# A change to a kernel

A Trainium2 kernel in raw Bass. Each change is traced through the code before it is run; then its result is given, and at the end why.

## The inputs

The reference program's inputs, by name, type and shape:

~~~text
x: float32 [3125, 128]
src: int32 [103125]
dst: int32 [103125]
edge_type_8: int32 [103125]
edge_weight: float32 [103125]
L0_gnn_V: float32 [4, 128, 128]
L0_gnn_w_comp: float32 [8, 4]
L0_gnn_loop_w: float32 [128, 128]
L0_gnn_bias: float32 [128]
L0_gnn_ffn_w: float32 [128, 128]
L0_gnn_ffn_b: float32 [128]
L0_gnn_ln_g: float32 [128]
L0_gnn_ln_b: float32 [128]
L1_gnn_Wq1: float32 [128, 128]
L1_gnn_bq1: float32 [128]
L1_gnn_Wk1: float32 [128, 128]
L1_gnn_bk1: float32 [128]
L1_gnn_Wv1: float32 [128, 128]
L1_gnn_bv1: float32 [128]
L1_gnn_Ws1: float32 [128, 128]
L1_gnn_bs1: float32 [128]
L1_gnn_Wq2: float32 [128, 128]
L1_gnn_bq2: float32 [128]
L1_gnn_Wk2: float32 [128, 128]
L1_gnn_bk2: float32 [128]
L1_gnn_Wv2: float32 [128, 128]
L1_gnn_bv2: float32 [128]
L1_gnn_Ws2: float32 [128, 128]
L1_gnn_bs2: float32 [128]
~~~

## The kernel

This version passes the check below. Parts that the changes do not touch are left out, as marked.

~~~python
from contextlib import ExitStack
import concourse.bass as bass
from concourse import mybir
F32 = mybir.dt.float32
BF16 = mybir.dt.bfloat16
I32 = mybir.dt.int32
U32 = mybir.dt.uint32
ALU = mybir.AluOpType
ACT = mybir.ActivationFunctionType
AX = mybir.AxisListType
NODES, EDGES, D = 3125, 103125, 128
RELS, BASES = 8, 4
HEADS, HD = 2, 64
T = 25
R = NODES // T
EC = EDGES // R
SLOTS = 64
COLS = 34
PAD = COLS * 128
# ... lines 20 to 29 left out
class Steps:
    def __init__(self, eng, sem, done=0):
        self.eng, self.sem, self.done = eng, sem, done
    def __call__(self, ins):
        ins.then_inc(self.sem, 1)
        self.done = self.done + 1
        self.eng.wait_ge(self.sem, self.done)
def is_int(t):
    return isinstance(t, int)
def inside(t):
    return not is_int(t) or 0 <= t < T
def half(t, par):
    if is_int(t):
        return t // 2
    return (t - par) // 2
def wait(eng, sem, value):
    if not is_int(value) or value > 0:
        eng.wait_ge(sem, value)
def build(nc, a, out):
    ctx = ExitStack()
    with ctx:
        ctx.enter_context(nc.allow_non_contiguous_dma(reason="small transposed rows"))
        def dram(name, shape, dt):
            return nc.dram_tensor(name, shape, dt, kind="Internal").ap()
        m = {
# ... lines 55 to 58 left out
            "x1": dram("x1", (NODES, D), F32),
            "bias": dram("bias", (T, 128, NODES), F32),
        }
        kept = ExitStack()
        with kept:
            def sb(name, shape, dt):
                return kept.enter_context(nc.sbuf_tensor(name, shape, dt))
            m["eye"] = sb("eye", [128, 128], F32)
            m["ones"] = sb("ones", [128, 128], F32)
            m["xT"] = sb("xT", [128, NODES], F32)
            m["ps"] = [kept.enter_context(nc.psum_tensor(f"ps{i}", [128, 512], F32)) for i in range(8)]
            m["loop_w"], m["loop_bias"] = sb("loop_w", [128, D + 1], F32), sb("loop_bias", [1, D + 1], F32)
            m["ffnT"], m["ffn_b"] = sb("ffnT", [D, D], F32), sb("ffn_b", [1, D], F32)
            m["ln_g"], m["ln_b"] = sb("ln_g", [R, D], F32), sb("ln_b", [R, D], F32)
            for layer in (1, 2):
                for c in "qvs":
                    m[f"W{c}{layer}"] = sb(f"W{c}{layer}", [D, D], F32)
                m[f"Wk{layer}"] = sb(f"Wk{layer}", [D, HEADS, 2, HD], F32)
                m[f"bq{layer}"], m[f"bk{layer}"] = sb(f"bq{layer}", [D, 1], F32), sb(f"bk{layer}", [D, HEADS], F32)
                m[f"bv{layer}"], m[f"bs{layer}"] = sb(f"bv{layer}", [1, D], F32), sb(f"bs{layer}", [1, D], F32)
            with ExitStack() as first:
# ... lines 80 to 86 stand in the diff
                m["iota"] = sb1("iota", [128, 128], F32)
# ... lines 88 to 97 stand in the diff
def prepare(nc, a, m):
    ctx = ExitStack()
    with ctx:
        def sb(name, shape, dt):
            return ctx.enter_context(nc.sbuf_tensor(name, shape, dt))
        def sem(name):
            return ctx.enter_context(nc.semaphore(name))
        x, xT, eye, ones, ps = m["x"], m["xT"], m["eye"], m["ones"], m["ps"]
        V = sb("V", [128, BASES, D], F32)
        comp = sb("comp", [128, RELS * BASES], F32)
        W = sb("W", [128, RELS, D], F32)
        rows = sb("rel_rows", [128, 2, RELS, D], F32)
# ... lines 110 to 122 left out
        f_in, f_ps, f_ok = sem("f_in"), sem("f_ps"), sem("f_ok")
        count = sb("count", [R, T + 4], F32)
# ... lines 125 to 127 left out
        pad_rec = sb("pad_rec", [128, COLS, 3], F32)
        pad_src = sb("pad_src", [128, COLS, 2], F32)
        x_in, v_in, w_in, e_in, n_in = sem("x_in"), sem("v_in"), sem("w_in"), sem("e_in"), sem("n_in")
        const, dve, sent = sem("const"), sem("dve_p"), sem("sent")
        xt_ps, xt_ok, w_ok = sem("xt_ps"), sem("xt_ok"), sem("w_ok")
        rel_ps, rel_a = sem("rel_ps"), sem("rel_a")
        rel_out = [sem("rel_out0"), sem("rel_out1")]
        rec_ok, src_ok, pad_ok, cnt_ok, cnt_ps = sem("rec_ok"), sem("src_ok"), sem("pad_ok"), sem("cnt_ok"), sem("cnt_ps")
        block = ctx.enter_context(nc.Block())
        groups = [(g, min(4, T - g)) for g in range(0, T, 4)]
        def load_constants(sp):
            def load(to, src):
                sp.dma_start(to, src).then_inc(w_in, 16)
# ... lines 141 to 143 left out
            load(m["ffn_b"][:, :], a["L0_gnn_ffn_b"].rearrange("(a n) -> a n", a=1))
            load(m["ln_g"][:, :], a["L0_gnn_ln_g"].partition_broadcast(R))
            load(m["ln_b"][:, :], a["L0_gnn_ln_b"].partition_broadcast(R))
# ... lines 147 to 157 left out
        def _(sp):
# ... lines 159 to 168 left out
            for t in range(T):
                n = min(128, NODES - 128 * t)
                sp.wait_ge(rel_a, t + 1)
                sp.dma_start(table[128 * t:128 * t + n], rows[0:n, t % 2]).then_inc(rel_out[t % 2], 16)
# ... lines 173 to 176 left out
        def _(pool):
            nc.gpsimd.iota(m["iota"][:, :], pattern=[[1, 128]], base=0, channel_multiplier=0,
                           allow_small_or_imprecise_dtypes=True).then_inc(const, 1)
            nc.gpsimd.memset(ones[:, :], 1.0).then_inc(const, 1)
# ... lines 181 to 192 left out
        def _(pe):
# ... lines 194 to 203 left out
            for t in range(T):
# ... lines 205 to 207 left out
                for h in range(2):
                    last = nc.tensor.matmul(ps[4 + 2 * (t % 2) + h][0:n, :], xT[:, 128 * t:128 * t + n],
# ... lines 210 to 212 left out
            nc.tensor.transpose(ps[3][:, 0:D], ffn[:, :], eye[:, :]).then_inc(f_ps, 1)
            pe.wait_ge(cnt_ok, 1)
            nc.tensor.matmul(ps[2][:, 0:T + 4], ones[0:R, 0:128], count[:, :], start=True, stop=True).then_inc(cnt_ps, 1)
        @block.scalar
        def _(act):
            for n, (g, k) in enumerate(groups):
                act.wait_ge(xt_ps, n + 1)
                nc.scalar.copy(xT[:, g * R:(g + k) * R], ps[n % 2][:, 0:k * R]).then_inc(xt_ok, 1)
            for t in range(T):
# ... lines 222 to 225 left out
                for h in range(2):
                    last = nc.scalar.copy(rows[0:n, t % 2, 4 * h:4 * h + 4, :],
# ... lines 228 to 230 left out
            nc.scalar.copy(m["ffnT"][:, :], ps[3][:, 0:D]).then_inc(f_ok, 1)
        @block.vector
        def _(v):
            then = Steps(v, dve)
            V_ = nc.vector
            V_.memset(pad_rec[:, :, :], 0.0)
            V_.memset(count[:, :], 0.0)
# ... lines 238 to 241 left out
            for r in range(RELS):
                V_.tensor_scalar(W[:, r, :], V[:, 0, :], comp[:, BASES * r:BASES * r + 1], None, ALU.mult)
            then(V_.memset(bad[:, :], 0.0))
            for b in range(1, BASES):
                for r in range(RELS):
                    last = V_.scalar_tensor_tensor(W[:, r, :], V[:, b, :], comp[:, BASES * r + b:BASES * r + b + 1],
                                                   W[:, r, :], ALU.mult, ALU.add)
# ... lines 249 to 254 left out
            for t in range(1, T + 1):
                then(V_.tensor_scalar(junk[:, :], df[:, 0:EC], float(R * t), None, ALU.is_lt, ALU.add, accum_out=count[:, t:t + 1]))
            then(V_.tensor_tensor(junk[:, :], df[:, 0:EC], df[:, 1:EC + 1], ALU.is_gt))
            then(V_.tensor_reduce(count[:, T + 2:T + 3], junk[:, :], AX.X, ALU.add))
            then(V_.tensor_tensor(junk[:, :], df[:, 0:EC], df[:, SLOTS:EC + SLOTS], ALU.is_equal))
            V_.tensor_reduce(count[:, T + 3:T + 4], junk[:, :], AX.X, ALU.add).then_inc(cnt_ok, 1)
# ... lines 261 to 263 left out
            V_.scalar_tensor_tensor(rec[:, :, 0], tf[:, :], float(NODES), sf[:, :], ALU.mult, ALU.add)
            V_.tensor_copy(rec[:, :, 1], df[:, 0:EC])
            V_.tensor_copy(rec[:, :, 2], wf[:, :]).then_inc(rec_ok, 1)
            then(V_.tensor_scalar(cf[:, :], sf[:, :], 1.0 / R, -0.496, ALU.mult, ALU.add))
# ... lines 268 to 270 left out
            V_.scalar_tensor_tensor(srcs[:, :, 0], cf[:, :], -float(R), sf[:, :], ALU.mult, ALU.add).then_inc(src_ok, 1)
# ... lines 272 to 275 left out
            then(V_.tensor_tensor(sizes[:, :], m["starts"][0:1, 1:T + 1], m["starts"][0:1, 0:T], ALU.subtract))
            then(V_.tensor_scalar(sizes[:, :], sizes[:, :], float(PAD), None, ALU.is_gt))
            then(V_.tensor_reduce(large[:, :], sizes[:, :], AX.X, ALU.add))
            then(V_.tensor_tensor(bad[:, 0:1], bad[:, 0:1], bad[:, 1:2], ALU.add))
            then(V_.tensor_tensor(bad[:, 0:1], bad[:, 0:1], large[:, :], ALU.add))
            then(V_.tensor_scalar(m["flag"][:, :], bad[:, 0:1], 0.0, None, ALU.is_gt))
def message(nc, a, m):
    ctx = ExitStack()
    with ctx:
        def sb(name, shape, dt):
# ... lines 286 to 292 stand in the diff
        rel = [sb(f"rel_at{i}", [128, COLS], U32) for i in range(2)]
        ell = [sb(f"slots{i}", [128, SLOTS * 2], F32) for i in range(2)]
        eidx = [sb(f"slots_at{i}", [128, 1], U32) for i in range(2)]
        deg = [sb(f"degree{i}", [128, 1], F32) for i in range(2)]
        xt = [sb(f"xT_tile{i}", [128, R], F32) for i in range(2)]
        start = sb("tile_start", [128, 1], F32)
# ... lines 299 to 312 left out
        psA, psS, psC, psT, psK = ps[0:2], ps[2], ps[3:5], ps[5:7], ps[7]
        const, dve, gps = sem("m_const"), sem("dve_m"), sem("pool_m")
        rel_ok, hot_ok, scaled = sem("rel_ok"), sem("hot_ok"), sem("scaled")
        win_in = [sem("win_in0"), sem("win_in1")]
        g_in = [sem("g_in0"), sem("g_in1")]
        ell_in = [sem("ell_in0"), sem("ell_in1")]
        out_ok = [sem("bias_out0"), sem("bias_out1")]
        xt_ok, agg, deg_ok, st_ok, eidx_ok = sem("xt_ok_m"), sem("agg"), sem("deg_ok"), sem("st_ok"), sem("eidx_ok")
# ... lines 321 to 329 stand in the diff
            settled = Steps(pool, gps, 1)
            def settle():
                pool.wait_ge(gps, settled.done)
# ... lines 333 to 338 stand in the diff
                                    base=0, pattern=[[1, 128]], channel_multiplier=-1).then_inc(const, 1)
            def slots(u, par):
                pool.wait_ge(eidx_ok, u + 1)
                if not is_int(u) or u >= 2:
                    pool.wait_ge(codes_ok, u - 1)
# ... lines 344 to 349 stand in the diff
                    pool.wait_ge(rel_ok, t + 1)
                    if not is_int(t) or t >= 2:
                        pool.wait_ge(agg, t - 1)
                    settle()
# ... lines 354 to 364 stand in the diff
                at = sp.value_load(m["start_rows"][0:1, bass.ds(t, 1)], min_val=0, max_val=EDGES)
                if not is_int(t) or t >= 2:
                    sp.wait_ge(hot_ok, t - 1)
                    sp.wait_ge(scaled, t - 1)
                sp.dma_start(win[par][:, :], m["records"][bass.ds(at, PAD), :].rearrange("(p n) c -> p (n c)", p=128)).then_inc(win_in[par], 16)
            window(0, 0)
            sp.wait_ge(const, 2)
            def step(t, par):
# ... lines 373 to 390 stand in the diff
            V.memset(tiny[:, :], 1.0e-37)
            V.memset(bias[0][96:128, :], 0.0)
            V.memset(bias[1][96:128, :], 0.0)
            V.tensor_copy(iob[:, :], iota[:, :])
            V.engine_nop().then_inc(const, 1)
            V.tensor_copy(nodes[:, :], iota[:, 0:R]).then_inc(dve, 1)
            v_.wait_ge(dve, 1)
            v_.wait_ge(const, 2)
            def rows_at(t, par):
                v_.wait_ge(win_in[par], (half(t, par) + 1) * 16)
                if not is_int(t) or t >= 2:
                    v_.wait_ge(g_in[par], half(t, par) * (16 * COLS))
                V.tensor_copy(rel[par][:, :], win[par].rearrange("p (j c) -> p j c", c=3)[:, :, 0]).then_inc(rel_ok, 1)
            def main(t, par, then):
                v_.wait_ge(win_in[par], (half(t, par) + 1) * 16)
                w3 = win[par].rearrange("p (j c) -> p j c", c=3)
                if not is_int(t) or t >= 2:
                    v_.wait_ge(agg, t - 1)
                V.tensor_tensor(A[:, par, :, :], nodes[:, :].unsqueeze(1).to_broadcast([128, COLS, R]),
                                w3[:, :, 1:2].to_broadcast([128, COLS, R]), ALU.is_equal).then_inc(hot_ok, 1)
                v_.wait_ge(hot_ok, t + 1)
                then(V.tensor_scalar_add(nodes[:, :], nodes[:, :], float(R)))
            def onehots(v, par, then):
                v_.wait_ge(ell_in[par], (half(v, par) + 1) * 16)
                wait(v_, codes_ok, v)
                then(V.tensor_scalar(off[:, :], iota[:, 0:SLOTS], deg[par][:, :], -512.0, ALU.is_ge, ALU.mult))
                slot = ell[par].rearrange("p (s c) -> p c s", c=2)
                for k in range(2):
                    last = V.tensor_tensor(codes[:, k, :, :], slot[:, k:k + 1, :].to_broadcast([128, 2, SLOTS]),
                                           off[:, :].unsqueeze(1).to_broadcast([128, 2, SLOTS]), ALU.add)
                then(last)
                V.tensor_scalar_add(codes[:, 1, 1, :], codes[:, 1, 1, :], float(T)).then_inc(codes_ok, 1)
                v_.wait_ge(codes_ps, v + 1)
                wait(v_, lh_ok, v)
                for q in range(2):
                    rows = slice(64 * q, 64 * (q + 1))
                    last = V.tensor_copy(codesT[rows, :, :], psK[rows, 0:256].rearrange("p (k q n) -> p k q n", k=2, q=2)[:, :, q, :])
                then(last)
                if not is_int(v) or v >= 1:
                    v_.wait_ge(c_ps, v * CH)
                V.tensor_tensor(L[:, :, :], iob[:, 0:R].unsqueeze(1).to_broadcast([128, PAIRS, R]),
                                codesT[:, 0, 0:PAIRS].unsqueeze(2).to_broadcast([128, PAIRS, R]), ALU.is_equal)
                V.tensor_tensor(H[:, :, :], iob[:, 0:2 * T].unsqueeze(1).to_broadcast([128, PAIRS, 2 * T]),
# ... lines 434 to 440 stand in the diff
                v_.wait_ge(deg_ok, u + 1)
                v_.wait_ge(st_ok, u + 1)
                if not is_int(u) or u >= 2:
                    v_.wait_ge(ell_in[par], half(u, par) * 16)
                V.tensor_scalar(eidx[par][:, :], psS[:, 0:1], start[:, :], None, ALU.add).then_inc(eidx_ok, 1)
            def bias_rows(v, par, then):
                if not is_int(v) or v >= 2:
                    v_.wait_ge(out_ok[par], half(v, par) * 16)
                for j in range(CH):
                    n = v * CH + j
                    row = bias[par][0:R, CW * j:CW * j + cw[j]]
                    v_.wait_ge(ln_ok, n + 1)
# ... lines 453 to 459 stand in the diff
                    onehots(t - 2, par, then)
                if inside(t):
                    main(t, par, then)
                if inside(t - 1):
# ... lines 464 to 473 stand in the diff
            def step(t, par):
# ... lines 475 to 480 stand in the diff
                                                    codes[:, k].rearrange("p q s -> p (q s)"),
                                                    eye[:, PAIRS * q:PAIRS * q + 64], start=True, stop=True)
                    last.then_inc(codes_ps, 1)
                if inside(u):
                    pe.wait_ge(xt_ok, u + 1)
                    if not is_int(u) or u >= 2:
                        pe.wait_ge(deg_ok, u - 1)
                    acc = psA[1 - par][0:R, 0:D + 1]
                    nc.tensor.matmul(acc, xt[1 - par][:, :], loopw[:, :], start=True, stop=False)
                    nc.tensor.matmul(acc, ones[0:1, 0:R], lbias[:, :], start=False, stop=False)
                    pe.wait_ge(hot_ok, u + 1)
                    pe.wait_ge(scaled, u + 1)
                    for j in range(COLS):
# ... lines 494 to 499 stand in the diff
                    for j in range(CH):
                        if not is_int(v) or v * CH + j >= 2:
                            pe.wait_ge(c_ok, v * CH + j - 1)
                        for i in range(pairs[j]):
                            p = 10 * j + i
                            last = nc.tensor.matmul(psC[(par + j) % 2][0:R, 2 * T * i:2 * T * (i + 1)], L[:, p, :], H[:, p, :],
# ... lines 506 to 511 stand in the diff
                            pe.wait_ge(ln_ok, v * CH + j - 1)
                            pe.wait_ge(masked, v * CH + j - 1)
# ... lines 514 to 520 stand in the diff
                v, u, up = t - 2, t - 1, 1 - par
                if inside(u):
                    if not is_int(u) or u >= 2:
                        act.wait_ge(agg, u - 1)
                    nc.scalar.copy(xt[up][:, :], xT[:, bass.ds(u * R, R)]).then_inc(xt_ok, 1)
                    act.wait_ge(g_in[up], (half(u, up) + 1) * (16 * COLS))
                    for j in range(COLS):
                        last = nc.scalar.mul(G[:, up, j, 0:D], G[:, up, j, 0:D], win[up][:, 3 * j + 2:3 * j + 3])
                    last.then_inc(scaled, 1)
                if inside(v):
                    if not is_int(v) or v >= 1:
                        act.wait_ge(t_ps, v * CH)
                    for j in range(CH):
                        act.wait_ge(c_ps, v * CH + j + 1)
                        k = pairs[j]
                        for q in range(2):
                            src = psC[(par + j) % 2][0:R, 0:2 * T * k].rearrange("p (i q c) -> p i q c", i=k, q=2)[:, :, q, :]
# ... lines 538 to 543 stand in the diff
                        if not is_int(v) or n >= 2:
# ... lines 545 to 552 stand in the diff
        def sb(name, shape, dt):
            return ctx.enter_context(nc.sbuf_tensor(f"{name}_any", shape, dt))
        def sem(name):
            return ctx.enter_context(nc.semaphore(f"{name}_any"))
        h, xT, ones, iota, ps = (m[k] for k in ("h", "xT", "ones", "iota", "ps"))
        edges = sb("edges", [128, BLOCKS, 3], F32)
        lohi = sb("lohi", [128, BLOCKS, 2], F32)
# ... lines 560 to 572 left out
        rows = sb("bias_rows", [128, NODES], F32)
# ... lines 574 to 576 left out
        z = {n: sem(n) for n in names}
# ... lines 578 to 582 left out
        def _(sp):
# ... lines 584 to 586 left out
            with sp.Fori(0, BLOCKS) as b:
                sp.wait_ge(z["g_in"], (b + 1) * 16)
                sp.dma_start(m["messages"][bass.ds(b, 1), :, :].rearrange("a p f -> (a p) f"), G[:, :]).then_inc(z["stored"], 16)
            sp.wait_ge(z["stored"], 16 * (BLOCKS + 1))
            with sp.Fori(0, T) as t:
                with sp.Fori(0, BLOCKS) as b:
                    sp.wait_ge(z["summed"], t * SUMS + b + 1)
                    sp.dma_start(G[:, :], m["messages"][bass.ds(b, 1), :, :].rearrange("a p f -> (a p) f")).then_inc(z["m_in"], 16)
                sp.wait_ge(z["dve"], 1 + (t + 1) * CHAIN)
                sp.dma_start(m["bias"][bass.ds(t, 1), :, :].rearrange("a p n -> (a p) n"), rows[:, :]).then_inc(z["bias_out"], 16)
            sp.wait_ge(z["bias_out"], 16 * (T + 1))
        @block.gpsimd
        def _(pool):
            nc.gpsimd.iota(every[:, :], pattern=[[1, NODES]], base=0, channel_multiplier=0,
                           allow_small_or_imprecise_dtypes=True).then_inc(z["iota_ok"], 1)
            nc.gpsimd.memset(spare[:, :], 0.0).then_inc(z["settled"], 1)
            with pool.Fori(0, BLOCKS) as b:
                pool.wait_ge(z["at_ok"], b + 1)
                pool.wait_ge(z["settled"], b + 1)
                nc.gpsimd.tensor_tensor(spare[:, :], spare[:, :], spare[:, :], ALU.add).then_inc(z["settled"], 1)
                nc.gpsimd.indirect_dma_start(out=G[:, :], out_offset=None, in_=m["rel_table"],
                                             in_offset=bass.IndirectOffsetOnAxis(ap=at[:, :], axis=0)).then_inc(z["g_in"], 16)
        @block.scalar
        def _(act):
            with act.Fori(0, T) as t:
                act.wait_ge(z["dve"], 1 + t * CHAIN)
                nc.scalar.copy(xt[:, :], xT[:, bass.ds(t * R, R)]).then_inc(z["xt_ok"], 1)
# ... lines 614 to 618 left out
        def _(pe):
            pe.wait_ge(z["e_in"], 32)
            with pe.Fori(0, T) as t:
# ... lines 622 to 624 left out
                nc.tensor.matmul(ps[CH][0:R, 0:D], ones[0:1, 0:R], lbias[:, :], start=False, stop=False)
# ... lines 626 to 639 left out
        def _(v):
# ... lines 641 to 643 left out
            V.memset(rows[96:128, :], 0.0)
            V.tensor_copy(nodes[:, :], iota[:, 0:R])
            v.wait_ge(z["e_in"], 32)
            v.wait_ge(z["iota_ok"], 1)
            V.scalar_tensor_tensor(srcs[:, :, 0], lohi[:, :, 1], float(R), lohi[:, :, 0], ALU.mult, ALU.add).then_inc(z["dve"], 1)
# ... lines 649 to 651 left out
            with v.Fori(0, BLOCKS) as b:
                v.wait_ge(z["stored"], (b + 1) * 16)
                V.tensor_copy(at[:, :], edges[:, bass.ds(b, 1), 0:1].rearrange("p a c -> p (a c)")).then_inc(z["at_ok"], 1)
            with v.Fori(0, T) as t:
                with v.Fori(0, BLOCKS) as b:
                    then = Steps(v, z["dve"], 1 + t * CHAIN + b * 4)
                    v.wait_ge(z["summed"], t * SUMS + b + 1)
                    V.tensor_copy(cur[:, 0:3], edges[:, bass.ds(b, 1), :].rearrange("p a c -> p (a c)"))
                    then(V.tensor_copy(cur[:, 3:4], srcs[:, bass.ds(b, 1), :].rearrange("p a c -> p (a c)")))
# ... lines 661 to 664 left out
                    then(V.tensor_scalar(G[:, :], G[:, :], cur[:, 2:3], None, ALU.mult))
                then = Steps(v, z["dve"], 1 + t * CHAIN + 4 * BLOCKS)
                v.wait_ge(z["summed"], (t + 1) * SUMS)
                v.wait_ge(z["ln_ok"], t + 1)
                v.wait_ge(z["bias_out"], 16 * (t + 1))
                V.tensor_scalar_max(h[:, bass.ds(t, 1), :].rearrange("p a f -> p (a f)"), ps[CH][0:R, 0:D], 0.0)
                for j in range(CH):
                    last = V.tensor_scalar(rows[0:R, CW * j:CW * j + cw[j]], ps[j][0:R, 0:cw[j]], 0.0, NEG, ALU.is_equal, ALU.mult)
# ... lines 673 to 685 stand in the diff
    with ctx:
        def sb(name, shape, dt):
            return ctx.enter_context(nc.sbuf_tensor(name, shape, dt))
        def sem(name):
            return ctx.enter_context(nc.semaphore(name))
        x, xT, h, eye, ones, ps = m["x"], m["xT"], m["h"], m["eye"], m["ones"], m["ps"]
        ffnT, ffnb, gain, shift = m["ffnT"], m["ffn_b"], m["ln_g"], m["ln_b"]
        hT = [sb(f"hT{i}", [D, 4 * R], F32) for i in range(2)]
        y = sb("y_rows", [R, T, D], F32)
        shifted = sb("x_shifted", [R, T, D], F32)
        stats = [sb(f"stats{i}", [R, T, 6], F32) for i in range(2)]
        mean = [sb(f"mean{i}", [R, T, 2], F32) for i in range(2)]
        rstd = [sb(f"rstd{i}", [R, T, 1], F32) for i in range(2)]
        half_power = sb("minus_half", [R, 4, 1], F32)
        dve, h_ps, h_ok, y_ps, y_ok, x_ok, t_ps, t_ok, asked, rooted, half_ok, shift_ok, kept = (
            sem("f_" + n) for n in ("dve", "h_ps", "h_ok", "y_ps", "y_ok", "x_ok", "t_ps", "t_ok", "asked", "rooted",
                                    "half_ok", "shift_ok", "kept"))
# ... lines 703 to 708 left out
        def _(sp):
            for n, (g, k) in enumerate(groups):
                sp.wait_ge(x_ok, n + 1)
                sp.dma_start(m["x1"].rearrange("(t p) f -> p t f", p=R)[:, g:g + k, :], x[:, g:g + k, :]).then_inc(kept, 16)
            sp.wait_ge(kept, 16 * N)
        @block.gpsimd
        def _(pool):
            nc.gpsimd.memset(half_power[:, :, :], -0.5).then_inc(half_ok, 1)
            pool.wait_ge(half_ok, 1)
            for i, (which, n) in enumerate(powers):
                g, k = groups[n]
                if which == 0:
                    nc.gpsimd.tensor_tensor(shifted[:, g:g + k, :], x[:, g:g + k, :],
                                            shift[:, :].unsqueeze(1).to_broadcast([R, k, D]), ALU.add).then_inc(shift_ok, 1)
                pool.wait_ge(asked, i + 1)
                r = rstd[which][:, g:g + k, :]
                nc.gpsimd.tensor_tensor(r, r, half_power[:, 0:k, :], ALU.pow).then_inc(rooted, 1)
        @block.tensor
        def _(pe):
            def turn_h(n):
                g, k = groups[n]
                if n >= 2:
                    pe.wait_ge(h_ok, n - 1)
                for i in range(k):
                    last = nc.tensor.transpose(ps[n % 2][:, i * R:(i + 1) * R], h[:, g + i, :], eye[0:R, 0:R])
                last.then_inc(h_ps, 1)
            def turn_x(n):
                g, k = groups[n]
                pe.wait_ge(x_ok, n + 1)
                if n >= 2:
                    pe.wait_ge(t_ok, n - 1)
                for i in range(k):
                    last = nc.tensor.transpose(ps[4 + n % 2][:, i * R:(i + 1) * R], x[:, g + i, :], eye[0:R, 0:R])
                last.then_inc(t_ps, 1)
            turn_h(0)
            for n, (g, k) in enumerate(groups):
                if n + 1 < N:
                    turn_h(n + 1)
                pe.wait_ge(h_ok, n + 1)
                if n >= 2:
                    pe.wait_ge(y_ok, n - 1)
                for i in range(k):
                    to = ps[2 + n % 2][0:R, i * D:(i + 1) * D]
                    nc.tensor.matmul(to, ones[0:1, 0:R], ffnb[:, :], start=True, stop=False)
                    last = nc.tensor.matmul(to, hT[n % 2][:, i * R:(i + 1) * R], ffnT[:, :], start=False, stop=True)
                last.then_inc(y_ps, 1)
# ... lines 755 to 759 left out
        def _(act):
            def turn(n):
                g, k = groups[n]
                act.wait_ge(t_ps, n + 1)
                nc.scalar.copy(xT[:, g * R:(g + k) * R], ps[4 + n % 2][:, 0:k * R]).then_inc(t_ok, 1)
            for n, (g, k) in enumerate(groups):
                act.wait_ge(h_ps, n + 1)
                if n >= 2:
                    act.wait_ge(y_ps, n - 1)
                nc.scalar.copy(hT[n % 2][:, 0:k * R], ps[n % 2][:, 0:k * R]).then_inc(h_ok, 1)
# ... lines 770 to 774 left out
        def _(v):
            then = Steps(v, dve)
            V = nc.vector
            def moments(rows, which, n, eps):
                g, k = groups[n]
                for i in range(k):
                    last = V.bn_stats(stats[which][:, g + i, :], rows[:, g + i, :])
                then(last)
                for i in range(k):
                    last = V.bn_aggr(mean[which][:, g + i, :], stats[which][:, g + i, :])
                then(last)
                V.tensor_scalar_add(rstd[which][:, g:g + k, :], mean[which][:, g:g + k, 1:2], eps).then_inc(asked, 1)
            for stage, n in stages:
                g, k = groups[n]
                if stage > 0:
                    v.wait_ge(rooted, powers.index((stage - 1, n)) + 1)
                if stage == 0:
                    v.wait_ge(y_ps, n + 1)
                    V.tensor_tensor(y[:, g:g + k, :], ps[2 + n % 2][0:R, 0:k * D].rearrange("p (t f) -> p t f", f=D),
                                    x[:, g:g + k, :], ALU.add).then_inc(y_ok, 1)
                    v.wait_ge(y_ok, n + 1)
# ... lines 796 to 805 left out
                else:
                    for i in range(g, g + k):
                        last = V.tensor_scalar(x[:, i, :], y[:, i, :], mean[1][:, i, 0:1], rstd[1][:, i, :], ALU.subtract, ALU.mult)
                    last.then_inc(x_ok, 1)
def norm_rows(V, then, to, rows, stats, mean, rstd, k, eps, asked, root, spare=None):
    for i in range(k):
        last = V.bn_stats(stats[:, i, :], rows[:, i, :])
    then(last)
    if spare is not None:
        V.memset(spare, 0.0).then_inc(then.sem, 1)
        then.done = then.done + 1
    for i in range(k):
        last = V.bn_aggr(mean[:, i, :], stats[:, i, :])
    then(last)
    V.tensor_scalar_add(rstd[:, 0:k, :], mean[:, 0:k, 1:2], eps).then_inc(asked, 1)
    root()
    for i in range(k):
        last = V.tensor_scalar(to[:, i, :], rows[:, i, :], mean[:, i, 0:1], rstd[:, i, :], ALU.subtract, ALU.mult)
    return last
def conv(nc, a, m, layer, out):
    ctx = ExitStack()
    with ctx:
        def sb(name, shape, dt):
            return ctx.enter_context(nc.sbuf_tensor(f"{name}_l{layer}", shape, dt))
        def sem(name):
            return ctx.enter_context(nc.semaphore(f"{name}_l{layer}"))
        eye, ones, ps = m["eye"], m["ones"], m["ps"]
# ... lines 833 to 846 left out
        S = [sb(f"scores{i}", [R, HEADS, NODES], F32) for i in range(2)]
# ... lines 848 to 852 left out
        rows = [sb(f"rows{i}", [R, 1, D], F32) for i in range(2)]
# ... lines 854 to 856 left out
        stats, mean, rstd = sb("stats", [R, 1, 6], F32), sb("mean", [R, 1, 2], F32), sb("rstd", [R, 1, 1], F32)
        half_power = sb("minus_half", [R, 1, 1], F32)
        spare, spare2 = sb("spare", [R, 1], F32), sb("spare2", [R, 1], F32)
# ... lines 860 to 863 left out
        z = {n: sem(n) for n in names}
        b_in = [sem("b_in0"), sem("b_in1")]
        x_in = [sem("x_rows_in0"), sem("x_rows_in1")]
        out_ok = [sem("rows_out0"), sem("rows_out1")]
        groups = [(g, min(4, T - g)) for g in range(0, T, 4)]
        cw = widths()
        psS, psT, psO = ps[0:4], ps[4:6], ps[6:8]
# ... lines 871 to 879 left out
        def chunk_out(eng, u, i):
            if i in ON_V:
                wait(eng, z["pt"], u * len(ON_V) + (on_v[i] + 1))
            else:
                wait(eng, z["pa_ok"], u * (NT - len(ON_V)) + (i - on_v[i] + 1))
        @block.sync
        def _(sp):
            def step(t, par):
                if inside(t):
                    if not is_int(t) or t >= 2:
                        sp.wait_ge(z["masked"], (t - 1) * NT)
                    sp.dma_start(bias[par][:, :], m["bias"][bass.ds(t, 1), :, :].rearrange("a p n -> (a p) n")).then_inc(b_in[par], 16)
                if layer == 2 and inside(t):
                    if not is_int(t) or t >= 2:
                        sp.wait_ge(z["asked"], t - 1)
                    sp.dma_start(x_old[par][:, 0, :], m["x1"][bass.ds(t * R, R), :]).then_inc(x_in[par], 16)
                if layer == 2 and inside(t - 2):
                    sp.wait_ge(z["rows_ok"], t - 1)
                    sp.dma_start(out[bass.ds((t - 2) * R, R), :], rows[par][:, 0, :]).then_inc(out_ok[par], 16)
# ... lines 899 to 903 left out
        def _(pool):
# ... lines 905 to 908 left out
            def split_q(t):
# ... lines 910 to 913 left out
                nc.gpsimd.tensor_tensor(spare3[:, :], half_power[:, 0, :], half_power[:, 0, :], ALU.mult).then_inc(z["pool"], 1)
# ... lines 915 to 919 left out
                nc.gpsimd.tensor_tensor(qsmall[:, 1, :], qrest[:, :], qsmall[:, 0, :], ALU.subtract).then_inc(z["pool"], 1)
            split_q(0)
            def step(t, par):
                if inside(t + 1):
                    split_q(t + 1)
                if inside(t - 2):
                    if not is_int(t) or t >= 4:
                        pool.wait_ge(z["o_ps"], t - 3)
                    nc.gpsimd.tensor_copy(x_now[par][:, :], inT[:, bass.ds((t - 2) * R, R)]).then_inc(z["x_cur"], 1)
                if layer == 2 and inside(t - 2):
                    pool.wait_ge(z["asked"], t - 1)
                    nc.gpsimd.tensor_tensor(rstd[:, :, :], rstd[:, :, :], half_power[:, :, :], ALU.pow).then_inc(z["rooted"], 1)
            pipeline_loop(pool, step)
        @block.tensor
        def _(pe):
            for j in range(CH):
# ... lines 936 to 945 left out
                for i in range(k):
                    to = ps[4 + j % 2][0:R, i * D:(i + 1) * D]
# ... lines 948 to 954 left out
            def product(u, up, i):
                hd, c = i // CH, i % CH
                chunk_out(pe, u, i)
                to = psO[up][0:HD + 1, R * hd:R * (hd + 1)]
# ... lines 959 to 971 left out
            def step(t, par):
                u, up, w = t - 1, 1 - par, t - 2
                for j in range(CH):
# ... lines 975 to 998 left out
                    if j == 2 and inside(w):
# ... lines 1000 to 1004 left out
                        to = psO[par][0:R, 0:D]
                        nc.tensor.matmul(to, ones[0:1, 0:R], bs[:, :], start=True, stop=False)
                        nc.tensor.matmul(to, x_now[par][:, :], W["s"][:, :], start=False, stop=True).then_inc(z["o_ps"], 1)
                    if layer == 1 and j == 5 and inside(w):
                        pe.wait_ge(z["rows_ok"], w + 1)
                        nc.tensor.transpose(psO[par][:, 128:128 + R], rows[par][:, 0, :], eye[0:R, 0:R]).then_inc(z["r_ps"], 1)
            pipeline_loop(pe, step)
        @block.scalar
        def _(act):
            def k_mid(n):
                j, hd = n // 2, n % 2
                act.wait_ge(z["krest_ok"], n + 1)
                nc.scalar.copy(kparts[:, hd, 1, CW * j:CW * j + cw[j]], krest[n % 2][:, 0:cw[j]]).then_inc(z["kmid_ok"], 1)
            for n in range(KU):
# ... lines 1019 to 1024 left out
                if hd == 1:
                    g, k = groups[j]
                    act.wait_ge(z["v_ps"], j + 1)
                    nc.scalar.copy(vals[:, g:g + k, :, 0:HD], ps[4 + j % 2][0:R, 0:k * D].rearrange("p (t h f) -> p t h f", h=HEADS, f=HD)).then_inc(z["v_ok"], 1)
# ... lines 1029 to 1038 left out
            def sums_out(w, par):
# ... lines 1040 to 1042 left out
                nc.scalar.copy(OT[par][:, :, :], psO[par][0:HD + 1, 0:2 * R].rearrange("p (h n) -> p h n", h=HEADS)).then_inc(z["ot_ok"], 1)
            def step(t, par):
# ... lines 1045 to 1055 left out
                if inside(u):
                    for i in range(NT):
# ... lines 1058 to 1065 left out
                        nc.scalar.copy(PT[(2 * up + i) % 4][:, 0:cw[c]], psT[i % 2][0:R, 0:cw[c]]).then_inc(z["pa_ok"], 1)
# ... lines 1067 to 1075 left out
            def turned(w, par):
                act.wait_ge(z["r_ps"], w + 1)
                nc.scalar.copy(m["hT"][:, bass.ds(w * R, R)], psO[par][:, 128:128 + R]).then_inc(z["r_ok"], 1)
# ... lines 1079 to 1081 left out
        def _(v):
            V = nc.vector
            V.memset(qT[:, NODES:NODES + R], 0.0)
            def k_low(n):
# ... lines 1086 to 1090 left out
                V.tensor_tensor(kparts[own, hd, 2, at], krest[n % 2][own, 0:cw[j]], kparts[own, hd, 1, at], ALU.subtract).then_inc(z["k_ok"], 1)
            for n in range(KU):
# ... lines 1093 to 1096 left out
                V.scalar_tensor_tensor(krest[n % 2][:, 0:cw[j]], ps[(2, 3, 6, 7)[n % 4]][:, 0:cw[j]], bk[:, hd:hd + 1],
                                       kparts[:, hd, 0, CW * j:CW * j + cw[j]], ALU.add, ALU.subtract).then_inc(z["krest_ok"], 1)
# ... lines 1099 to 1103 left out
                V.tensor_scalar(qT[:, CW * j:CW * j + cw[j]], ps[j % 2][:, 0:cw[j]], bq[:, :], float(HD) ** -0.5, ALU.add, ALU.mult).then_inc(z["q_ok"], 1)
            k_low(KU - 1)
            def finish(w, par, then):
# ... lines 1107 to 1111 left out
                if layer == 2 and (not is_int(w) or w >= 2):
                    v.wait_ge(out_ok[par], half(w, par) * 16)
# ... lines 1114 to 1121 left out
                else:
                    v.wait_ge(x_in[par], (half(w, par) + 1) * 16)
                    then(V.tensor_tensor(r[:, :, :], r[:, :, :], x_old[par][:, :, :], ALU.add))
                    norm_rows(V, then, r, r, stats, mean, rstd, 1, 1.0e-5, z["asked"],
                              lambda: v.wait_ge(z["rooted"], w + 1), spare2[:, :]).then_inc(z["rows_ok"], 1)
                v.wait_ge(z["rows_ok"], w + 1)
            CHAIN = 2 if layer == 1 else 6
            def step(t, par):
                u, up, w = t - 1, 1 - par, t - 2
                then = Steps(v, z["dve"], w * CHAIN if not is_int(w) else CHAIN * max(0, w))
                if inside(t):
                    v.wait_ge(b_in[par], (half(t, par) + 1) * 16)
# ... lines 1134 to 1136 left out
                for j in range(CH):
                    if inside(t):
                        v.wait_ge(z["carried"], t * CH + j) if not is_int(t) or t * CH + j > 0 else None
# ... lines 1140 to 1181 left out
~~~

## The check

Each version is built for the chip and then run in the instruction-level simulator with its race detector on. The run must end, and the outputs must be finite and agree with the reference within bounds. A version can fail by a data race, a semaphore race, a deadlock, NaN or inf, wrong values, a read of memory that it has not written, or a refusal by the build. The simulator fills memory that was never written with NaN and refuses most reads of bytes that still belong to an earlier tile. The race detector takes semaphore waits and drains, with what follows from them, as order. Queue order serves between TensorE's matmuls and transposes, except in the row-tile case below; on another engine it does not order a compute instruction's write after an earlier compute instruction's read, whatever the distance. It also counts as data races, when nothing orders them, two engines on one PSUM bank and 32-partition quadrant, reads included; two matmuls from different row tiles of one tiling mode into one bank and quadrant; and two Pool instructions in which different Q7 cores both read or both write the same 16 partitions, the cores being counted from each operand's start partition. A wait on an engine's compute instruction covers its earlier compute instructions. Most reads of SBUF or PSUM bytes last written under another tensor's name are refused, padding included.

## Change 1, to the kernel above

~~~diff
--- before.py
+++ after.py
@@ -80,7 +80,6 @@
                 def sb1(name, shape, dt):
                     return first.enter_context(nc.sbuf_tensor(name, shape, dt))
                 m["x"] = sb1("x_rows", [R, T, D], F32)
-                m["h"] = sb1("h_rows", [R, T, D], F32)
                 m["starts"] = sb1("starts", [128, T + 2], F32)
                 m["start_rows"] = sb1("start_rows", [1, T + 2], I32)
                 m["flag"] = sb1("flag", [1, 1], I32)
@@ -88,10 +87,11 @@
                 prepare(nc, a, m)
                 irregular = nc.values_load(m["flag"][0:1, 0:1], min_val=0, max_val=1)
                 with nc.If(irregular):
+                    m["h"] = sb1("h_rows", [R, T, D], F32)
                     message_any(nc, a, m)
+                    first_norms(nc, a, m)
                 with nc.Else():
                     message(nc, a, m)
-                first_norms(nc, a, m)
             m["hT"] = sb("hT", [128, NODES], F32)
             conv(nc, a, m, 1, None)
             conv(nc, a, m, 2, out)
@@ -286,7 +286,7 @@
             return ctx.enter_context(nc.sbuf_tensor(name, shape, dt))
         def sem(name):
             return ctx.enter_context(nc.semaphore(name))
-        h, xT, eye, ones, iota, starts, ps = (m[k] for k in ("h", "xT", "eye", "ones", "iota", "starts", "ps"))
+        x, xT, eye, ones, iota, starts, ps = (m[k] for k in ("x", "xT", "eye", "ones", "iota", "starts", "ps"))
         G = sb("gathered", [128, 2, COLS, D + 1], F32)
         A = sb("dst_onehot", [128, 2, COLS, R], F32)
         win = [sb(f"window{i}", [128, COLS * 3], F32) for i in range(2)]
@@ -321,9 +321,25 @@
         codes_ok, codes_ps, lh_ok = sem("codes_ok"), sem("codes_ps"), sem("lh_ok")
         c_ps, c_ok, t_ps, ln_ok, masked, bias_ok = (sem("c_ps"), sem("c_ok"), sem("t_ps"), sem("ln_ok"), sem("masked"),
                                                     sem("bias_ok"))
-        SLOTS_AFTER = COLS - 6
+        ROOTS_AFTER = 10
+        SLOTS_AFTER = COLS - 3
         pairs = [min(10, PAIRS - 10 * j) for j in range(CH)]
         cw = widths()
+        AFTER = 4
+        gain, shift, ffnT, ffnb = m["ln_g"], m["ln_b"], m["ffnT"], m["ffn_b"]
+        hrow = [sb(f"m_h_rows{i}", [R, D], F32) for i in range(2)]
+        hT = sb("m_hT", [D, R], F32)
+        ya = [sb(f"m_y_rows{i}", [R, D], F32) for i in range(2)]
+        yb = [sb(f"z_rows{i}", [R, D], F32) for i in range(2)]
+        shifted = [sb(f"x_shifted{i}", [R, D], F32) for i in range(2)]
+        xnew = [sb(f"x1_rows{i}", [R, D], F32) for i in range(2)]
+        roots = [sb(f"m_rstd{i}", [R, 2], F32) for i in range(2)]
+        means = [[sb(f"m_mean{which}_{i}", [R, 2], F32) for i in range(2)] for which in range(2)]
+        stats = [sb(f"m_stats{which}", [R, 6], F32) for which in range(2)]
+        half_power, spare2 = sb("minus_half_m", [R, 2], F32), sb("spare2", [R, 1], F32)
+        h_ps, h_ok, y_ps, y_ok, x_ok, x_ps, x_t_ok, asked, rooted, nrm = (
+            sem("m_" + n) for n in ("h_ps", "h_ok", "y_ps", "y_ok", "x_ok", "x_ps", "x_t_ok", "asked", "rooted", "norms"))
+        kept = [sem("x1_out0"), sem("x1_out1")]
         block = ctx.enter_context(nc.Block())
         @block.gpsimd
         def _(pool):
@@ -333,6 +349,7 @@
                 nc.gpsimd.tensor_tensor(spare[:, :], spare[:, :], spare[:, :], ALU.add).then_inc(gps, 1)
                 settled.done = settled.done + 1
             nc.gpsimd.memset(spare[:, :], 0.0)
+            nc.gpsimd.memset(half_power[:, :], -0.5)
             nc.gpsimd.memset(tri[:, :], 1.0).then_inc(gps, 1)
             pool.wait_ge(gps, 1)
             nc.gpsimd.affine_select(out=tri[:, :], in_=tri[:, :], compare_op=ALU.is_gt, fill=0.0,
@@ -344,6 +361,9 @@
                 settle()
                 nc.gpsimd.indirect_dma_start(out=ell[par][:, :], out_offset=None, in_=m["sources"],
                                              in_offset=bass.IndirectOffsetOnAxis(ap=eidx[par][:, :], axis=0)).then_inc(ell_in[par], 16)
+            def root(t, par):
+                pool.wait_ge(asked, t - 2)
+                nc.gpsimd.tensor_tensor(roots[1 - par][:, :], roots[1 - par][:, :], half_power[:, :], ALU.pow).then_inc(rooted, 1)
             def step(t, par):
                 settled.done = 1 + (min(t, T) + max(0, t - 1) if is_int(t) else t * 2 - 1)
                 if inside(t):
@@ -354,11 +374,15 @@
                     for j in range(COLS):
                         nc.gpsimd.indirect_dma_start(out=G[:, par, j, 0:D], out_offset=None, in_=m["rel_table"],
                                                      in_offset=bass.IndirectOffsetOnAxis(ap=rel[par][:, j:j + 1], axis=0)).then_inc(g_in[par], 16)
+                        if j == ROOTS_AFTER and (not is_int(t) or t >= 3):
+                            root(t, par)
                         if j == SLOTS_AFTER and inside(t - 1):
                             slots(t - 1, 1 - par)
-                elif inside(t - 1):
-                    slots(t - 1, 1 - par)
-            pipeline_loop(pool, step)
+                else:
+                    root(t, par)
+                    if inside(t - 1):
+                        slots(t - 1, 1 - par)
+            pipeline_loop(pool, step, AFTER)
         @block.sync
         def _(sp):
             def window(t, par):
@@ -373,18 +397,25 @@
                 v = t - 2
                 if inside(t + 1):
                     window(t + 1, 1 - par)
+                if inside(t - 4):
+                    sp.wait_ge(x_ok, t - 3)
+                    sp.dma_start(m["x1"][bass.ds((t - 4) * R, R), :], xnew[par][:, :]).then_inc(kept[par], 16)
                 if inside(v):
                     sp.wait_ge(bias_ok, (v + 1) * CH)
                     sp.dma_start(m["bias"][bass.ds(v, 1), :, :].rearrange("a p n -> (a p) n"), bias[par][:, :]).then_inc(out_ok[par], 16)
-            pipeline_loop(sp, step)
+            pipeline_loop(sp, step, AFTER)
             sp.wait_ge(out_ok[0], 16 * ((T + 1) // 2))
             sp.wait_ge(out_ok[1], 16 * (T // 2))
+            sp.wait_ge(kept[0], 16 * ((T + 1) // 2))
+            sp.wait_ge(kept[1], 16 * (T // 2))
             sp.wait_ge(win_in[T % 2], 16 * ((T + 1) // 2))
         @block.vector
         def _(v_):
             V = nc.vector
             V.memset(deg[0][:, :], 0.0)
             V.memset(deg[1][:, :], 0.0)
+            V.memset(roots[0][:, :], 1.0)
+            V.memset(roots[1][:, :], 1.0)
             V.memset(G[:, :, :, D:D + 1], 1.0)
             V.memset(loopw[:, D:D + 1], 0.0)
             V.memset(lbias[:, D:D + 1], 0.0)
@@ -434,7 +465,9 @@
                                 codesT[:, 1, 0:PAIRS].unsqueeze(2).to_broadcast([128, PAIRS, 2 * T]), ALU.is_equal).then_inc(lh_ok, 1)
             def sums(u, par, then):
                 v_.wait_ge(agg, u + 1)
-                V.tensor_scalar_max(h[:, bass.ds(u, 1), :].rearrange("p a f -> p (a f)"), psA[par][0:R, 0:D], 0.0)
+                if not is_int(u) or u >= 2:
+                    v_.wait_ge(h_ps, u - 1)
+                V.tensor_scalar_max(hrow[par][:, :], psA[par][0:R, 0:D], 0.0)
                 wait(v_, eidx_ok, u)
                 V.tensor_copy(start[:, :], starts[:, bass.ds(u, 1)])
                 V.tensor_copy(deg[par][0:R, :], psA[par][0:R, D:D + 1]).then_inc(deg_ok, 1)
@@ -453,7 +486,31 @@
                     V.tensor_scalar(row, psT[(par + j) % 2][0:R, 0:cw[j]], 0.0, NEG, ALU.is_equal, ALU.mult).then_inc(masked, 1)
                     v_.wait_ge(masked, n + 1)
                     V.tensor_tensor(row, row, lns[(par + j) % 2][:, 0:cw[j]], ALU.add).then_inc(bias_ok, 1)
+            def moments(rows, which, par, to, eps, then):
+                then(V.bn_stats(stats[which][:, :], rows))
+                V.memset(spare2[:, :], 0.0).then_inc(then.sem, 1)
+                then.done = then.done + 1
+                then(V.bn_aggr(means[which][par][:, :], stats[which][:, :]))
+                return V.tensor_scalar_add(to, means[which][par][:, 1:2], eps)
+            def first(n, par, then):
+                xs = x[:, bass.ds(n, 1), :].rearrange("p a f -> p (a f)")
+                v_.wait_ge(y_ps, n + 1)
+                V.tensor_tensor(ya[par][:, :], psK[0:R, 384:512], xs, ALU.add).then_inc(y_ok, 1)
+                V.tensor_tensor(shifted[par][:, :], xs, shift[:, :], ALU.add)
+                v_.wait_ge(y_ok, n + 1)
+                return moments(ya[par][:, :], 0, par, roots[par][:, 0:1], 1.0e-8, then)
+            def second(n, par, then):
+                then(V.scalar_tensor_tensor(yb[par][:, :], ya[par][:, :], means[0][par][:, 0:1], gain[:, :], ALU.subtract, ALU.mult))
+                then(V.scalar_tensor_tensor(yb[par][:, :], yb[par][:, :], roots[par][:, 0:1], shifted[par][:, :], ALU.mult, ALU.add))
+                return moments(yb[par][:, :], 1, par, roots[1 - par][:, 1:2], 1.0e-5, then)
+            def third(n, par):
+                if not is_int(n) or n >= 2:
+                    v_.wait_ge(x_ps, n - 1)
+                    v_.wait_ge(kept[par], half(n, par) * 16)
+                V.tensor_scalar(xnew[par][:, :], yb[par][:, :], means[1][par][:, 0:1], roots[1 - par][:, 1:2],
+                                ALU.subtract, ALU.mult).then_inc(x_ok, 1)
             def step(t, par):
+                count = Steps(v_, nrm, 5 * min(max(0, t - 3), T) + 3 * min(max(0, t - 2), T) if is_int(t) else 8 * t - 21)
                 base = 1 + min(t, T) + 3 * max(0, t - 2) if is_int(t) else 4 * t - 5
                 then = Steps(v_, dve, base)
                 if inside(t - 2):
@@ -464,10 +521,20 @@
                     sums(t - 1, 1 - par, then)
                 if inside(t + 1):
                     rows_at(t + 1, 1 - par)
+                last = None
+                if not is_int(t) or t >= 3:
+                    v_.wait_ge(rooted, t - 2)
+                if inside(t - 4):
+                    third(t - 4, par)
+                if inside(t - 3):
+                    last = second(t - 3, 1 - par, count)
                 if inside(t - 2):
                     bias_rows(t - 2, par, then)
+                    last = first(t - 2, par, count)
+                if last is not None:
+                    last.then_inc(asked, 1)
             rows_at(0, 0)
-            pipeline_loop(v_, step)
+            pipeline_loop(v_, step, AFTER)
         @block.tensor
         def _(pe):
             pe.wait_ge(const, 2)
@@ -475,6 +542,8 @@
                 v, u = t - 2, t - 1
                 if inside(v):
                     pe.wait_ge(codes_ok, v + 1)
+                    if not is_int(v) or v >= 1:
+                        pe.wait_ge(y_ok, v)
                     for k in range(2):
                         for q in range(2):
                             last = nc.tensor.matmul(psK[:, 128 * k + 64 * q:128 * k + 64 * (q + 1)],
@@ -494,6 +563,8 @@
                         last = nc.tensor.matmul(acc, A[:, 1 - par, j, :], G[:, 1 - par, j, :], start=False, stop=(j == COLS - 1))
                     last.then_inc(agg, 1)
                     pe.wait_ge(deg_ok, u + 1)
+                    if not is_int(t) or t >= 5:
+                        pe.wait_ge(x_t_ok, t - 4)
                     nc.tensor.matmul(psS[:, 0:1], tri[:, :], deg[1 - par][:, :], start=True, stop=True).then_inc(st_ok, 1)
                 if inside(v):
                     pe.wait_ge(lh_ok, v + 1)
@@ -506,6 +577,7 @@
                                                     start=True, stop=True)
                         last.then_inc(c_ps, 1)
                 if inside(v):
+                    nc.tensor.transpose(psK[:, 256:256 + R], hrow[par][:, :], eye[0:R, 0:R]).then_inc(h_ps, 1)
                     pe.wait_ge(c_ok, v * CH + CH)
                     for j in range(CH):
                         if not is_int(v) or v * CH + j >= 2:
@@ -514,7 +586,15 @@
                         for i in range(cw[j] // R):
                             last = nc.tensor.transpose(psT[(par + j) % 2][0:R, R * i:R * (i + 1)], CT[:, 4 * j + i, 0:R], eye[0:R, 0:R])
                         last.then_inc(t_ps, 1)
-            pipeline_loop(pe, step)
+                if inside(v):
+                    pe.wait_ge(h_ok, v + 1)
+                    nc.tensor.matmul(psK[0:R, 384:512], ones[0:1, 0:R], ffnb[:, :], start=True, stop=False)
+                    nc.tensor.matmul(psK[0:R, 384:512], hT[:, :], ffnT[:, :], start=False, stop=True).then_inc(y_ps, 1)
+                if inside(t - 4):
+                    pe.wait_ge(eidx_ok, min(t, T) if is_int(t) else t)
+                    pe.wait_ge(x_ok, t - 3)
+                    nc.tensor.transpose(psS[:, 128:128 + R], xnew[par][:, :], eye[0:R, 0:R]).then_inc(x_ps, 1)
+            pipeline_loop(pe, step, AFTER)
         @block.scalar
         def _(act):
             def step(t, par):
@@ -538,6 +618,10 @@
                             dst = CT[:, :, PAIRS * q + 10 * j:PAIRS * q + 10 * j + k].rearrange("p c i -> p i c")
                             last = nc.scalar.copy(dst, src)
                         last.then_inc(c_ok, 1)
+                    act.wait_ge(h_ps, v + 1)
+                    if not is_int(v) or v >= 1:
+                        act.wait_ge(y_ps, v)
+                    nc.scalar.copy(hT[:, :], psK[:, 256:256 + R]).then_inc(h_ok, 1)
                     for j in range(CH):
                         n = v * CH + j
                         act.wait_ge(t_ps, n + 1)
@@ -545,8 +629,11 @@
                             act.wait_ge(bias_ok, n - 1)
                         nc.scalar.activation(lns[(par + j) % 2][:, 0:cw[j]], psT[(par + j) % 2][0:R, 0:cw[j]], ACT.Ln,
                                              bias=tiny[0:R, :]).then_inc(ln_ok, 1)
+                if inside(t - 4):
+                    act.wait_ge(x_ps, t - 3)
+                    nc.scalar.copy(xT[:, bass.ds((t - 4) * R, R)], psS[:, 128:128 + R]).then_inc(x_t_ok, 1)
             act.wait_ge(const, 2)
-            pipeline_loop(act, step)
+            pipeline_loop(act, step, AFTER)
 def message_any(nc, a, m):
     ctx = ExitStack()
     with ctx:
@@ -673,13 +760,13 @@
                 then(last)
                 then(V.tensor_tensor(rows[0:R, :], rows[0:R, :], lns[:, :], ALU.add))
                 then(V.tensor_scalar_add(nodes[:, :], nodes[:, :], float(R)))
-def pipeline_loop(eng, step):
+def pipeline_loop(eng, step, after=2):
     for t in range(FIRST):
         step(t, t % 2)
     with eng.Fori(0, (T - FIRST) // 2) as k:
         step(k * 2 + FIRST, FIRST % 2)
         step(k * 2 + FIRST + 1, (FIRST + 1) % 2)
-    for t in range(T, T + 2):
+    for t in range(T, T + after):
         step(t, t % 2)
 def first_norms(nc, a, m):
     ctx = ExitStack()
~~~

### Trace

1. Hunks in order.
- build: `h_rows` moves into the irregular branch, along with `first_norms`. The Else branch runs only `message`.
- message header: `x` replaces `h`.
- New declarations: `hrow`, `hT`, `ya`, `yb`, `shifted`, `xnew`, `roots`, `means`, `stats`, ten semaphores, `kept` pair, AFTER = 4, SLOTS_AFTER 28 to 31.
- Pool: memset of `half_power`; `root(t)` at j == 10, or in the else branch.
- SP: stores `xnew[par]` to x1 for tile t-4; final waits on `kept`.
- Vector: memset of `roots`; `sums` writes `hrow`; new `moments`, `first`, `second`, `third`.
- PE: a `y_ok` wait before the codes matmuls; an `x_t_ok` wait before the psS matmul; h transpose to psK[:,256:281]; y matmuls to psK[0:25,384:512]; x transpose to psS[:,128:153].
- ACT: copies psK to `hT`, and psS to xT for tile t-4.
- `pipeline_loop`: parameter `after`; with 4, the last integer steps are t = 25 to 28.

2. Does the symbolic loop start late enough? `inside(t-4)` is true for any symbolic t. `FIRST` is in left-out lines. T - FIRST must be even; a value of 5 gives t-4 = 1, while 3 would give -1. This is not decided by printed lines and carries no verdict.

3. Do `asked` and `rooted` balance? Vector raises `asked` at t = 2 (first(0)) through t = 26, and at t = 27 (second(24)): 26 in all. Pool's roots run for t = 3..28, 26 in all, the last waiting for `asked` 26. Vector at t = 28 waits `rooted` 26. The counts meet.

4. Are the right root columns used? At step t-1, `first` writes roots[1-par] column 0 and `second` writes roots[1-par] column 1. `root(t,par)` works on roots[1-par], both columns memset to 1.0 beforehand. `second` at t reads column 0 and `third` reads column 1 of roots[1-par]. This agrees. The operands are SBUF, so Pool may take them.

5. Is the `nrm` count right? `moments` adds 3, `second` adds 2 more. Base is 5(t-3)+3(t-2) = 8t-21. At t = 5 that is 19, and the integer form gives 10+9 = 19. At t = 27 it is 5*24+3*25 = 195, matching 24 seconds and 25 firsts.

6. psK traffic. Codes matmuls of tile v wait `y_ok` v, raised after `first(v-1)` read columns 384:512. The h transpose follows `lh_ok` v+1, which follows Vector's read of the codes. The y matmuls follow `h_ok` v+1, after ACT's read. `first` waits `y_ps`. At v = 24 the values are `y_ok` 24, `h_ok` 25, `y_ps` 25. The bank is used by one engine at a time. `start=True` on y clears bits of the bank but no open group lives there.

7. `hrow` reuse: `sums(u)` waits `h_ps` u-1, so tile u-2 of the same parity has been transposed, at PE step t-1. `hT` reuse: ACT waits `y_ps` v. `xnew` reuse: `third(n)` waits `x_ps` n-1 and `kept[par]` half*16; for n = 23 these are 22 and 176, both covering tile 21. Each is closed.

8. Could a cycle arise? Pool step t needs `asked` t-2, produced at the end of Vector step t-1. That needs PE step t-1, which needs gathers of tile t-2, already issued at Pool step t-2. PE's `x_t_ok` t-4 at step t needs ACT's step t-1, which needs PE's transpose at the end of step t-1, which needs `third` in Vector step t-1. No later step is demanded by an earlier one.

9. psS traffic in the middle, t = 10. PE waits `x_t_ok` 6, so ACT has finished reading tile 5's transpose. Then comes the start matmul, Vector reads column 0 and raises `eidx_ok` 10. PE waits `eidx_ok` 10 and `x_ok` 7, then transposes tile 6. ACT waits `x_ps` 7. This is ordered both ways.

10. psS in the tail. The `x_t_ok` wait stands inside `if inside(u):`, u = t-1. At t = 25, u = 24 and PE waits `x_t_ok` 21; good. At t = 26, u = 25 is outside, so the wait is gone. Is the transpose of tile 22 still ordered after ACT's copy of tile 21? PE waits `h_ok` 25 at this step. ACT issues that copy in its step 26, after its step-25 `nc.scalar.copy(xT...)`, and a wait on an engine's compute instruction covers its earlier compute ones. Closed.

11. At t = 27, v = 25 and u = 26 are both outside. PE's waits are only `pe.wait_ge(eidx_ok, 25)` and `pe.wait_ge(x_ok, 24)`, followed by the transpose of tile 23 into psS[:,128:153]. The read to protect is ACT's step-26 copy of tile 22, which raises `x_t_ok` 23.
 Does `x_ok` 24 imply it? `third(23)` follows `rooted` 25, `x_ps` 22 and `kept[1]` 176.
 - `rooted` 25 needs `asked` 25, from `first(24)` in Vector step 26. That needs `y_ps` 25, which PE issues before transposing tile 22.
 - `x_ps` 22 covers tile 21's transpose.
 - `kept[1]` 176 is a store of tile 21, ordered by Vector's `x_ok`.
 - Vector's waits on `ln_ok` reach up to 25*CH, and those ACT instructions precede the tile 22 copy.
 No chain reaches ACT's tile 22 copy.

12. The conflict is therefore a PE write against an ACT read of the same bytes, bank and quadrants. The Trainium skill's page "PSUM — Partial Sum Buffer" says the chip does not arbitrate TensorE writes against ScalarE reads in one bank and quadrant, and raises a collision error. The same gap recurs at t = 28: `x_ok` 25 rests on `x_ps` 23, `kept[0]` 192 and `rooted` 26, none of which follows ACT's copy of tile 23.

13. Remaining places. SP's final `kept` waits are 208 and 192 for 13 and 12 stores, which match. `ROOTS_AFTER` 10 and `SLOTS_AFTER` 31 lie below COLS = 34. ACT reads xT tile t-1 at step t and overwrites it at step t+3 after a wait on `x_ps`, which PE raises after waiting for that read's `xt_ok`. Total space cannot be formed from printed lines.

14. Weighing: the loop body appears ordered, handshakes complete, and no deadlock is found. The missing order at t = 27 holds on every schedule, because it is an absent edge rather than a timing matter. The race detector should report ACT's read of psS against PE's next transpose. The unseen `FIRST` is the main remaining doubt. The forecast is a data race.

Verdict before the run: it fails with a data race (chance of passing: 7 in 100).

### Result

The version failed with a data race.

~~~text
PsumBankConflict: PSUM bank conflict (core 0): PE WRITE(ps2) and the earlier Activation READ(ps2) both use PSUM bank 2, partitions 0-31, and nothing orders them: the earlier instruction is Activation instruction #1506 and engine PE is only synchronized with Activation instructions through #1505.
Prior Instruction I-5090 : ACT TensorCopy wait:S[m_x_ps]>=23 out=[dt.float32@xT_set+2750:[[3125, 128], [1, 125]]] in=[dt.float32@ps2_set+128:[[512, 128], [1, 125]]]  update:S[m_x_t_ok]++1
Current Instruction I-4414 :  PE Matmult wait:S[m_x_ok]>=24 out=[dt.float32@ps2_set+128:[[512, 128], [1, 125]]] in=[dt.float32@eye_set:[[128, 125], [1, 125]], dt.float32@x1_rows1_set:[[128, 125], [1, 128]]] start_tensor_calc=True stop_tensor_calc=True is_transpose=True tile_size=(128, 128) tile_position=(0, 0)  update:S[m_x_ps]++1
~~~

## Trying a fix

Step 11 found it: `m_x_ps` 23 marks ACT's copy of tile 22 (#1506, columns from 128), and `m_x_ok` 24 marks PE's transpose of tile 23 in `ps2`. An `x_t_ok` wait belongs beside the transpose, outside `inside(u)`; that also covers t = 28.

~~~diff
--- before.py
+++ after.py
@@ -592,4 +592,5 @@
                     nc.tensor.matmul(psK[0:R, 384:512], hT[:, :], ffnT[:, :], start=False, stop=True).then_inc(y_ps, 1)
                 if inside(t - 4):
+                    wait(pe, x_t_ok, t - 4)
                     pe.wait_ge(eidx_ok, min(t, T) if is_int(t) else t)
                     pe.wait_ge(x_ok, t - 3)
~~~

At t = 27 PE now waits for `x_t_ok` 23, raised by the copy of tile 22, and at t = 28 for 24. Each copy depends on the previous PE step's transpose, so no cycle forms. In earlier steps the wait repeats one already met, and at t = 4 the helper skips zero. No space is added. A later fault in the tail or in `conv` could still show, but the printed handshakes meet, so a pass is likely. Chance of passing: 88 in 100.

The patched version stopped with an error in the simulator.

~~~text
RuntimeError: Attempt to wait on semaphore #122 khi_ok_l2 but uncleared and last updated by cnt_ps
~~~

### A second try, on top of the first

The run shows the first fault gone: no bank conflict is reported, and one that it hid now shows. Number 122 belongs to `khi_ok_l2`, a semaphore of the second `conv`; before that it was `cnt_ps` of `prepare`, whose count still stands. `cnt_ps` stands last in the printed list there, so an unwinding `ExitStack` likely frees it first, and it is likely the first number handed out again. The change adds twelve semaphores to `message`, ten plus the `kept` pair, while `first_norms` keeps thirteen; likely the total now exceeds the numbers on hand. A repair can bring the count back. `first_norms` and `message` now stand in opposite branches, so only one of them runs, and they can share semaphores created before the branch.

~~~diff
--- before.py
+++ after.py
@@ -85,4 +85,5 @@
                 m["flag"] = sb1("flag", [1, 1], I32)
                 m["iota"] = sb1("iota", [128, 128], F32)
+                m["norm_sems"] = [first.enter_context(nc.semaphore(f"norm_sem{i}")) for i in range(13)]
                 prepare(nc, a, m)
                 irregular = nc.values_load(m["flag"][0:1, 0:1], min_val=0, max_val=1)
@@ -313,5 +314,5 @@
         psA, psS, psC, psT, psK = ps[0:2], ps[2], ps[3:5], ps[5:7], ps[7]
         const, dve, gps = sem("m_const"), sem("dve_m"), sem("pool_m")
-        rel_ok, hot_ok, scaled = sem("rel_ok"), sem("hot_ok"), sem("scaled")
+        (rel_ok, hot_ok), scaled = m["norm_sems"][10:12], sem("scaled")
         win_in = [sem("win_in0"), sem("win_in1")]
         g_in = [sem("g_in0"), sem("g_in1")]
@@ -338,7 +339,6 @@
         stats = [sb(f"m_stats{which}", [R, 6], F32) for which in range(2)]
         half_power, spare2 = sb("minus_half_m", [R, 2], F32), sb("spare2", [R, 1], F32)
-        h_ps, h_ok, y_ps, y_ok, x_ok, x_ps, x_t_ok, asked, rooted, nrm = (
-            sem("m_" + n) for n in ("h_ps", "h_ok", "y_ps", "y_ok", "x_ok", "x_ps", "x_t_ok", "asked", "rooted", "norms"))
-        kept = [sem("x1_out0"), sem("x1_out1")]
+        h_ps, h_ok, y_ps, y_ok, x_ok, x_ps, x_t_ok, asked, rooted, nrm = m["norm_sems"][0:10]
+        kept = [m["norm_sems"][12], sem("x1_out1")]
         block = ctx.enter_context(nc.Block())
         @block.gpsimd
@@ -786,7 +786,5 @@
         rstd = [sb(f"rstd{i}", [R, T, 1], F32) for i in range(2)]
         half_power = sb("minus_half", [R, 4, 1], F32)
-        dve, h_ps, h_ok, y_ps, y_ok, x_ok, t_ps, t_ok, asked, rooted, half_ok, shift_ok, kept = (
-            sem("f_" + n) for n in ("dve", "h_ps", "h_ok", "y_ps", "y_ok", "x_ok", "t_ps", "t_ok", "asked", "rooted",
-                                    "half_ok", "shift_ok", "kept"))
+        dve, h_ps, h_ok, y_ps, y_ok, x_ok, t_ps, t_ok, asked, rooted, half_ok, shift_ok, kept = m["norm_sems"]
         groups = [(g, min(4, T - g)) for g in range(0, T, 4)]
         N = len(groups)
~~~

Thirteen shared semaphores serve all of `first_norms` and thirteen of `message`. `message` now adds 27 of its own where the version before the change had 28, so the total falls one below that passing version's. Only one branch runs, so each shared count starts at zero, and number 12 alone takes DMA increments in either branch. The risk is that how freed numbers are reissued or cleared around a branch rests on unprinted code; `conv` may also hide a fault. Chance of passing: 77 in 100.

The patched version passed the check.

The two runs confirm the cure of the PSUM fault: the first reached `conv` with the `x_t_ok` wait alone, the second passed with shared semaphores added (not run on a chip). That the numbers had run out is a guess at unprinted allocation that the pass fits but does not prove. "repeats one already met" is wrong at t = 26, where `h_ok` 25 gives the order. The two branches give up separate semaphores.

## Why change 1 failed

A PSUM write by PE needs an order after ACT's last read of that bank and quadrant; this rule is the race detector's and the PSUM page's. Before the change, `message` made no transpose into `psS` and ACT copied nothing from it. A chip is exposed too if ACT's copy lags into PE's next transpose (not run).

The second rule is the simulator's: a semaphore number that still holds another name's count may not be waited on before it is cleared.

The trace in hindsight. The forecast was right. Steps 11 and 12 decided it, and the order that they follow holds. Steps 1 and 11 give ranges as if `R` were 25, but `NODES // T` is 125: the h transpose writes `psK[:, 256:381]`, the y matmuls `psK[0:125, 384:512]` and the x transpose `psS[:, 128:253]`, as the 125 columns in the message show for the last. The conflict is the same with the right ranges. Step 12's repeat at t = 28 recounts correctly; the patched version closes it by waiting for `x_t_ok` 24. Step 2 rested on the left-out `FIRST`; the patch leaves it alone, so the pass removes that doubt for the check only. Step 13 weighed space but not the number of semaphores, and the first try's run stopped on a semaphore that was not cleared.

To carry over. When a pipeline gains drain steps, list each wait under a stage guard such as `if inside(u):` and check, for every tail step where that guard is false, what still gives the order that the wait gave, here the PSUM write after the other engine's last read. Count the semaphores that the change adds as well.
